# A change to a kernel

A Trainium2 kernel in Tile. Each change is traced through the code before it is run; then its result is given, and at the end why.

## The inputs

The reference program's inputs, by name, type and shape:

~~~text
L0_attn_x: float32 [8, 512, 128]
L0_attn_Wq: float32 [128, 128]
L0_attn_Wk: float32 [128, 128]
L0_attn_Wv: float32 [128, 1024]
L0_attn_Wo: float32 [1024, 128]
L0_ffn_w_gate: float32 [128, 8]
L0_ffn_c_fc: float32 [8, 128, 384]
L0_ffn_c_proj: float32 [8, 192, 128]
L1_attn_Wq: float32 [128, 128]
L1_attn_Wk: float32 [128, 128]
L1_attn_Wv: float32 [128, 128]
L1_attn_Wb: float32 [4, 128]
L1_attn_Wdec: float32 [4, 128]
L1_attn_Wmix: float32 [4, 128]
L1_attn_mix_bias: float32 [4]
L1_attn_wq_conv: float32 [128, 4]
L1_attn_wk_conv: float32 [128, 4]
L1_attn_wv_conv: float32 [128, 4]
L1_attn_onorm_w: float32 [32]
L1_attn_Wo: float32 [128, 128]
L1_ffn_wqkv: float32 [2, 128, 1536]
L1_ffn_q_scale: float32 [2, 64]
L1_ffn_k_scale: float32 [2, 64]
L1_ffn_wo: float32 [2, 512, 128]
L1_ffn_ln_g: float32 [2, 128]
L1_ffn_ln_b: float32 [2, 128]
L1_ffn_w1: float32 [2, 128, 682]
L1_ffn_b1: float32 [2, 682]
L1_ffn_w2: float32 [2, 341, 128]
L1_ffn_b2: float32 [2, 128]
~~~

## The kernel

This version passes the check below. Parts that the changes do not touch are left out, as marked.

~~~python
from contextlib import ExitStack
import numpy as np
import concourse.bass as bass
import concourse.tile as tile
from concourse import mybir
from concourse.masks import make_identity
F32 = mybir.dt.float32
F32R = mybir.dt.float32r
BF16 = mybir.dt.bfloat16
I32 = mybir.dt.int32
AF = mybir.ActivationFunctionType
ALU = mybir.AluOpType
AX = mybir.AxisListType
PSUM = bass.MemoryType.PSUM
DRAM = bass.MemoryType.DRAM
P = 128
B, T, D = 8, 512, 128
N = B * T
NT = N // P
TPB = T // P
NEG = -1.0e30
def bc(ap, axis, n):
    u = ap.unsqueeze(axis)
    shape = list(u.shape)
    shape[axis] = n
    return u.to_broadcast(shape)
def strided(ap, dims):
    return bass.AP(tensor=ap.tensor, offset=ap.offset, ap=[list(ap.ap[0])] + [list(d) for d in dims])
class Consts:
    def __init__(self, nc, pool):
        self.ident = pool.tile([P, P], F32, name="ident")
        make_identity(nc, self.ident)
        self.ones = pool.tile([P, P], F32, name="ones")
        nc.vector.memset(self.ones, 1.0)
def rsqrt(nc, pool, v, tag):
    r = pool.tile(list(v.shape), F32, name=f"rsq_{tag}", tag=f"rsq{len(v.shape)}")
    h = pool.tile(list(v.shape), F32, name=f"rsh_{tag}", tag=f"rsh{len(v.shape)}")
    nc.scalar.activation(r, v, AF.Sqrt)
    nc.vector.reciprocal(r, r)
    nc.vector.tensor_tensor(h, r, r, ALU.mult)
    nc.vector.tensor_tensor(h, h, v, ALU.mult)
    nc.vector.tensor_scalar(h, h, -0.5, 1.5, ALU.mult, ALU.add)
    nc.vector.tensor_tensor(v, r, h, ALU.mult)
def layernorm_tokens(nc, pool, src, dst, tiles, tag):
    n = len(tiles)
    t0 = tiles[0]
    st = pool.tile([P, n, nc.vector.BN_STATS_DIM], F32, name=f"lnst_{tag}", tag="lnst")
    mv = pool.tile([P, n, 2], F32, name=f"lnmv_{tag}", tag="lnmv")
# ... lines 49 to 51 left out
    rs = pool.tile([P, n], F32, name=f"lnrs_{tag}", tag="lnrs")
# ... lines 53 to 56 left out
def moe_route(nc, pool, psum, psum2, cst, xn, xnT, w_gate, tab):
    E, CAP = 8, 512
    wg = pool.tile([P, E], F32, name="wg")
    nc.sync.dma_start(out=wg, in_=w_gate)
    lg_ps = psum.tile([P, NT, E], F32, name="lg_ps", tag="w")
    for t in range(NT):
        nc.tensor.matmul(lg_ps[:, t, :], lhsT=xnT[:, t * P : (t + 1) * P], rhs=wg, start=True, stop=True)
    lg = pool.tile([P, NT, E], F32, name="lg")
    nc.vector.tensor_copy(lg, lg_ps)
    mx = pool.tile([P, NT], F32, name="r_mx")
    nc.vector.tensor_reduce(mx, lg, AX.X, ALU.max)
    p = pool.tile([P, NT, E], F32, name="r_p")
    nc.vector.tensor_tensor(p, lg, bc(mx, 2, E), ALU.subtract)
    nc.scalar.activation(p, p, AF.Exp)
    sm = pool.tile([P, NT], F32, name="r_sm")
    nc.vector.tensor_reduce(sm, p, AX.X, ALU.add)
    nc.vector.reciprocal(sm, sm)
    nc.vector.tensor_tensor(p, p, bc(sm, 2, E), ALU.mult)
    rank = pool.tile([P, NT, E], F32, name="r_rank")
    nc.vector.memset(rank, 0.0)
    tmp = pool.tile([P, NT, E], F32, name="r_tmp")
    key = lg
    nc.vector.tensor_tensor(key, lg, bc(mx, 2, E), ALU.subtract)
    nc.vector.tensor_scalar(tmp, p, float(np.finfo(np.float32).tiny), None, ALU.is_ge)
    nc.vector.tensor_tensor(key, key, tmp, ALU.mult)
# ... lines 82 to 92 left out
    msk = pool.tile([P, NT, E], F32, name="r_msk")
    nc.vector.tensor_scalar(msk, rank, 2.0, None, ALU.is_lt)
    before = pool.tile([P, P], F32, name="before")
# ... lines 96 to 100 left out
    pre_ps = psum.tile([P, NT, E], F32, name="pre_ps", tag="w")
    nc.tensor.matmul(pre_ps.rearrange("p t e -> p (t e)"), lhsT=before, rhs=mskf, start=True, stop=True)
    cnt_ps = psum2.tile([P, NT, E], F32, name="cnt_ps", tag="c")
    nc.tensor.matmul(cnt_ps.rearrange("p t e -> p (t e)"), lhsT=cst.ones, rhs=mskf, start=True, stop=True)
    cnt = pool.tile([P, NT, E], F32, name="r_cnt")
    nc.vector.tensor_copy(cnt, cnt_ps)
    inc = pool.tile([P, NT, E], F32, name="r_inc")
    for e in range(E):
        nc.vector.tensor_tensor_scan(inc[:, :, e], cst.ones[:, 0:NT], cnt[:, :, e], 0.0, ALU.mult, ALU.add)
    pos = pool.tile([P, NT, E], F32, name="r_pos")
# ... lines 111 to 115 left out
    base_i = pool.tile([P, E], I32, name="r_basei")
    nc.gpsimd.iota(base_i, [[CAP, E]], base=0, channel_multiplier=0)
    base = pool.tile([P, E], F32, name="r_base")
# ... lines 119 to 121 left out
    for k in range(2):
        nc.vector.tensor_scalar(msk, rank, float(k), None, ALU.is_equal)
        wk = pool.tile([P, NT], F32, name=f"r_w{k}")
        sl = pool.tile([P, NT], F32, name=f"r_slot{k}")
        vl = pool.tile([P, NT], F32, name=f"r_vl{k}")
# ... lines 127 to 129 left out
        off = pool.tile([P, NT], F32, name=f"r_off{k}")
        nc.vector.tensor_scalar(off, vl, -65536.0, 65536.0, ALU.mult, ALU.add)
        nc.vector.tensor_tensor(off, off, sl, ALU.add)
        si = pool.tile([P, NT], I32, name=f"r_si{k}")
        nc.vector.tensor_copy(si, off)
        nc.vector.tensor_tensor(sl, sl, vl, ALU.mult)
        gi = pool.tile([P, NT], I32, name=f"r_gi{k}")
# ... lines 137 to 149 left out
def moe_experts(nc, pool, psum, cst, tab, tab2, c_fc, c_proj, experts):
    for e in experts:
        cfc = pool.tile([P, 384], F32, name=f"cfc{e}", tag="cfc")
        nc.sync.dma_start(out=cfc, in_=c_fc[e])
        cp0 = pool.tile([P, P], F32, name=f"cp0_{e}", tag="cp0")
        nc.sync.dma_start(out=cp0, in_=c_proj[e, 0:P, :])
        cp1 = pool.tile([64, P], F32, name=f"cp1_{e}", tag="cp1")
        nc.sync.dma_start(out=cp1, in_=c_proj[e, P:192, :])
        rows = slice(e * 512, (e + 1) * 512)
        xe = pool.tile([P, 4, P], F32, name=f"xe{e}", tag="xe")
        nc.sync.dma_start(out=xe, in_=tab[rows, :].rearrange("(t p) d -> p t d", p=P))
        tp = psum.tile([P, 4, P], F32, name=f"xe_ps{e}", tag="w")
        for t in range(4):
            nc.tensor.transpose(tp[:, t, :], xe[:, t, :], cst.ident)
        xeT = pool.tile([P, 512], F32, name=f"xeT{e}", tag="xeT")
        nc.scalar.copy(xeT, tp.rearrange("p t d -> p (t d)"))
        ms = []
        for c0, n in ((0, P), (P, 64)):
            aps = psum.tile([P, 512], F32, name=f"ea{e}_{c0}", tag="w")
            nc.tensor.matmul(aps[:n], lhsT=cfc[:, c0 : c0 + n], rhs=xeT, start=True, stop=True)
            sa = pool.tile([P, 512], F32, name=f"esa{e}_{c0}", tag="esa")
            nc.scalar.activation(sa[:n], aps[:n], AF.Silu)
            gps = psum.tile([P, 512], F32, name=f"eg{e}_{c0}", tag="w")
            nc.tensor.matmul(gps[:n], lhsT=cfc[:, 192 + c0 : 192 + c0 + n], rhs=xeT, start=True, stop=True)
            m = pool.tile([P, 512], F32, name=f"em{e}_{c0}", tag=f"em{c0}")
            nc.vector.tensor_tensor(m[:n], gps[:n], sa[:n], ALU.mult)
            ms.append(m)
        ops = psum.tile([P, 4, P], F32, name=f"eo{e}", tag="w")
# ... lines 178 to 181 left out
        oe = pool.tile([P, 4, P], F32, name=f"oe{e}", tag="xe")
        nc.vector.tensor_copy(oe, ops)
        nc.scalar.dma_start(out=tab2[rows, :].rearrange("(t p) d -> p t d", p=P), in_=oe)
def moe_combine(nc, pool, tab2, wts, gidx, gate, groups):
    for q in groups:
        for t in range(4 * q, 4 * q + 4):
            gs = []
            for k in range(2):
                g = pool.tile([P, P], F32, name=f"g{k}_{t}", tag=f"g{k}")
# ... lines 191 to 203 left out
class Attn0:
    def __init__(self, nc, ctx, tc, cst, wpool, dram, zeros, ones, Wq, Wk, Wv, Wo):
        self.nc, self.cst = nc, cst
        self.wqk = wpool.tile([P, 2, P], F32, name="wqk0")
        nc.sync.dma_start(out=self.wqk[:, 0, :], in_=Wq)
        nc.sync.dma_start(out=self.wqk[:, 1, :], in_=Wk)
        self.wv = wpool.tile([P, 1024], F32, name="wv0")
        self.wo = wpool.tile([P, 8, P], F32, name="wo0")
# ... lines 212 to 218 left out
        self.mask = wpool.tile([P, 512], BF16, name="mask0")
# ... lines 220 to 229 left out
        maskT = wpool.tile([P, P], F32, name="maskT0")
# ... lines 231 to 240 left out
        self.maskT = wpool.tile([P, P], BF16, name="maskT0b")
        nc.vector.tensor_copy(self.maskT, maskT)
        self.identb = wpool.tile([P, P], BF16, name="ident0b")
        nc.vector.tensor_copy(self.identb, cst.ident)
        self.qk_d, self.m_d = [], []
        for n in range(2):
            m_d = dram.tile([2, 8, T], F32, name=f"m_d{n}")
            self.m_d.append(m_d)
            self.qk_d.append([])
            for m in range(2):
                d = dram.tile([P, 4, T], F32, name=f"qk_d{n}_{m}")
                nc.sync.dma_start(out=d[:, 3, :], in_=(zeros, ones)[m])
                self.qk_d[n].append(d)
        self.r_d = [dram.tile([2, 4 * T], F32, name=f"r_d{n}") for n in range(4)]
        self.vp = ctx.enter_context(tc.tile_pool(name="a0v", bufs=2))
        self.qk = ctx.enter_context(tc.tile_pool(name="a0qk", bufs=2))
        self.sk = ctx.enter_context(tc.tile_pool(name="a0sk", bufs=2))
        self.pt = ctx.enter_context(tc.tile_pool(name="a0pt", bufs=2))
        self.cx = ctx.enter_context(tc.tile_pool(name="a0cx", bufs=1))
        self.sm = ctx.enter_context(tc.tile_pool(name="a0sm", bufs=4))
        self.psm = ctx.enter_context(tc.tile_pool(name="a0psm", bufs=2, space=PSUM))
        self.pss = ctx.enter_context(tc.tile_pool(name="a0pss", bufs=3, space=PSUM))
        self.psc = ctx.enter_context(tc.tile_pool(name="a0psc", bufs=2, space=PSUM))
    def values(self, psum, xnT, b, hf):
        nc = self.nc
        vb = self.vp.tile([P, 4, 8, 65], F32, name=f"vb{b}_{hf}", tag="vb")
        nc.gpsimd.memset(vb[:, :, :, 64:65], 1.0)
        for t in range(4):
            ps = psum.tile([P, 512], F32, name=f"v_ps{b}_{t}_{hf}", tag="w")
            nc.tensor.matmul(
                ps,
                lhsT=xnT[:, b * T + t * P : b * T + (t + 1) * P],
                rhs=self.wv[:, hf * 512 : (hf + 1) * 512],
                start=True,
                stop=True,
            )
            nc.scalar.copy(vb[:, t, :, 0:64], ps.rearrange("p (h d) -> p h d", d=64))
        return vb
    def stack(self, psum, xnT, b):
        nc = self.nc
        self.st = []
        for m in range(2):
            hl = self.qk.tile([P, 2, T], F32R, name=f"hl{b}_{m}", tag="hl")
            ps = psum.tile([P, T], F32, name=f"qk_ps{b}_{m}", tag="w")
            nc.tensor.matmul(ps, lhsT=self.wqk[:, m, :], rhs=xnT[:, b * T : (b + 1) * T], start=True, stop=True)
            nc.scalar.copy(hl[:, 0, :], ps)
            nc.vector.tensor_tensor(hl[:, 1, :], ps, hl[:, 0, :], ALU.subtract)
            d = self.qk_d[b % 2][m]
            nc.sync.dma_start(out=d[:, m : m + 2, :], in_=hl.bitcast(F32))
            r = 2 - 2 * m
            nc.sync.dma_start(out=d[:, r, :], in_=hl[:, 0, :].bitcast(F32))
            s = self.sk.tile([P, 4, T], F32R, name=f"{'QK'[m]}S{b}", tag="QK"[m])
            nc.sync.dma_start(
                out=s.bitcast(F32), in_=d.rearrange("p r t -> (p r) t").rearrange("(g p) t -> p g t", p=P)
            )
            self.st.append(s)
        return self.st
    def maxima(self, b, g, st, mxs):
        nc = self.nc
        q, k = st
        for qb in range(4):
            w = (qb + 1) * P
            for i in range(4):
                rows = slice(32 * i, 32 * i + 32)
                s = self.psm.tile([P, 512], F32, name=f"s{b}_{g}_{qb}_{i}", tag="m")
                nc.tensor.matmul(
                    s[:, 0:w], lhsT=q[rows, g, qb * P : (qb + 1) * P], rhs=k[rows, g, 0:w], start=True, stop=True
                )
                jk = self.sm.tile([P, 512], BF16, name=f"jk{b}_{g}_{qb}_{i}", tag="jk", bufs=2)
                h = 4 * (g % 2) + i
                nc.vector.tensor_tensor_reduce(
                    jk[:, 0:w],
                    s[:, 0:w],
                    self.mask[:, 512 - w : 512],
                    1.0,
                    -3.0e38,
                    ALU.add,
                    ALU.max,
                    accum_out=mxs[:, qb, h : h + 1],
                )
    def place_maxima(self, psum, b, hf, st, mxs):
        nc, cst = self.nc, self.cst
        ps = psum.tile([8, T], F32, name=f"m_ps{b}_{hf}", tag="w")
        for qb in range(4):
            nc.tensor.transpose(ps[:, qb * P : (qb + 1) * P], mxs[:, qb, :], cst.ident)
        mh = self.qk.tile([8, 2, T], F32R, name=f"mh{b}_{hf}", tag="hl")
        nc.scalar.activation(mh[:, 0, :], ps, AF.Copy, scale=-1.0)
        nc.vector.scalar_tensor_tensor(mh[:, 1, :], ps, -1.0, mh[:, 0, :], ALU.mult, ALU.subtract)
        d = self.m_d[hf]
        nc.sync.dma_start(out=d.rearrange("s h t -> h s t"), in_=mh.bitcast(F32))
        for k in range(2):
            nc.sync.dma_start(
                out=st[0][4 * k + 3 : P : 32, 2 * hf : 2 * hf + 2].bitcast(F32),
                in_=d[k].rearrange("(g i) t -> i g t", i=4),
            )
    PTC = (0, 512, 1024, 896)
    @staticmethod
    def head(hp, e):
        return 8 * (hp // 4) + hp % 4 + 4 * e
    def probs(self, b, hp, st):
        nc = self.nc
        q, k = st
        pt = self.pt.tile([P, 2, 1280], F32, name=f"pt{b}_{hp}", tag="pt")
        sc = float(8.0**-0.5)
        def block(s, c0, e, j):
            h = self.head(hp, e)
            g, i = h // 4, h % 4
            rows = slice(32 * i, 32 * i + 32)
            w = 512 - j * P
            nc.tensor.matmul(
                s[:, c0 : c0 + w], lhsT=k[rows, g, j * P : (j + 1) * P], rhs=q[rows, g, j * P : T],
                start=True, stop=False,
            )
            nc.tensor.matmul(s[:, c0 : c0 + P], lhsT=self.identb, rhs=self.maskT, start=False, stop=True)
        for e in range(2):
            for n, js in enumerate(((0,), (1, 3))):
                s = self.pss.tile([P, 512], F32, name=f"st{b}_{hp}_{e}_{n}", tag="s")
                for j in js:
                    block(s, self.PTC[j] - 512 * n, e, j)
                nc.scalar.activation(pt[:, e, 512 * n : 512 * n + 512], s, AF.Exp, scale=sc)
        s = self.pss.tile([P, 2, 256], F32, name=f"st{b}_{hp}_2", tag="s")
        for e in range(2):
            block(s.rearrange("p e q -> p (e q)"), 256 * e, e, 2)
        nc.scalar.activation(pt[:, :, 1024:1280], s, AF.Exp, scale=sc)
        return pt
    def weigh(self, b, hp, pt, vb, U):
        nc = self.nc
        for e in range(2):
            h = self.head(hp, e)
            c = self.psc.tile([65, T], F32, name=f"c{b}_{h}", tag="c")
            for j in range(4):
                c0 = self.PTC[j]
                nc.tensor.matmul(
                    c[:, j * P : T],
                    lhsT=vb[:, j, h % 8, :],
                    rhs=pt[:, e, c0 : c0 + T - j * P],
                    start=(j == 0),
                    stop=(j == 3),
                )
            nc.scalar.copy(U[:, 2 * (hp % 2) + e, :], c)
    def normalize(self, b, quad, U):
        nc = self.nc
        d = self.r_d[quad]
        nc.sync.dma_start(out=d[0:1, :].rearrange("o (e t) -> o e t", e=4), in_=U[64:65, :, :])
        rc = self.sm.tile([P, 16], F32, name=f"rc{b}_{quad}", tag="rc")
        nc.sync.dma_start(out=rc, in_=d[0, :].rearrange("(p k) -> p k", p=P))
        nc.vector.reciprocal(rc, rc)
        nc.sync.dma_start(out=d[1, :].rearrange("(p k) -> p k", p=P), in_=rc)
        R = self.cx.tile([64, 4, T], F32, name=f"R{b}_{quad}", tag="R")
        nc.sync.dma_start(out=R, in_=d[1:2, :].rearrange("o (e t) -> o e t", e=4).to_broadcast([64, 4, T]))
        ctxT = self.cx.tile([P, 2, T], F32, name=f"ctxT{b}_{quad}", tag="ctxT", bufs=4)
        for e in range(2):
            for k in range(2):
                nc.gpsimd.tensor_tensor(
                    ctxT[64 * e : 64 * e + 64, k, :], U[0:64, 2 * k + e, :], R[:, 2 * k + e, :], ALU.mult
                )
        return ctxT
    def project(self, psum, b, ctx):
        nc = self.nc
        sps = self.psc.tile([P, 4, P], F32, name=f"so_ps{b}", tag="c")
        for t in range(4):
            for hp in range(8):
                nc.tensor.matmul(
                    sps[:, t, :],
                    lhsT=ctx[hp // 2][:, hp % 2, t * P : (t + 1) * P],
                    rhs=self.wo[:, hp, :],
                    start=(hp == 0),
                    stop=(hp == 7),
                )
        s = self.cx.tile([P, 4, P], F32, name=f"s0_{b}", tag="s0", bufs=4)
        nc.vector.tensor_copy(s, sps)
        return s
    def run(self, psum, xnT, after, extra):
        halves = [(b, hf) for b in range(B) for hf in range(2)]
        steps = [(b, hp) for b in range(B) for hp in range(8)]
        sts, mx, vbs = {}, {}, {}
        def prepare(b, hf, k):
            if k == 0:
                if hf == 0:
                    sts[b] = self.stack(psum, xnT, b)
                mx[b, hf] = self.sm.tile([P, 4, 8], F32, name=f"mxs{b}_{hf}", tag="mxs", bufs=2)
            if k in (1, 2):
                self.maxima(b, 2 * hf + k - 1, sts[b], mx[b, hf])
            if k == 2:
                self.place_maxima(psum, b, hf, sts[b], mx[b, hf])
            if k == 3:
                vbs[b, hf] = self.values(psum, xnT, b, hf)
        for k in range(4):
            prepare(0, 0, k)
        ctx = []
        pt = self.probs(0, 0, sts[0])
        for n, (b, hp) in enumerate(steps):
            cur = pt
            hn = n // 4 + 1
            if n + 1 < len(steps):
                b1, hp1 = steps[n + 1]
                pt = self.probs(b1, hp1, sts[b1])
            if hn < len(halves):
                prepare(*halves[hn], hp % 4)
            if hp % 2 == 0:
                U = self.cx.tile([65, 4, T], F32, name=f"U{b}_{hp}", tag="U", bufs=3)
            self.weigh(b, hp, cur, vbs[b, hp // 4], U)
            if hp % 2 == 1:
                ctx.append(self.normalize(b, hp // 2, U))
            if hp == 7:
                old, ctx = ctx, []
            extra(n)
            if hp == 3 and b > 0:
                after(b - 1, self.project(psum, b - 1, old))
        after(B - 1, self.project(psum, B - 1, old))
def layer0(nc, tc, cst, a, xin, x1, dram):
    with ExitStack() as ctx:
        big = ctx.enter_context(tc.tile_pool(name="l0big", bufs=1))
        psum = ctx.enter_context(tc.tile_pool(name="l0ps", bufs=1, space=PSUM))
        wp = ctx.enter_context(tc.tile_pool(name="l0w", bufs=1))
        rp = ctx.enter_context(tc.tile_pool(name="l0r", bufs=1))
        lp = ctx.enter_context(tc.tile_pool(name="l0ln", bufs=1))
        ep = ctx.enter_context(tc.tile_pool(name="l0e", bufs=1))
        gp = ctx.enter_context(tc.tile_pool(name="l0g", bufs=2))
        xn = big.tile([P, NT, D], F32, name="xn0")
        xnT = big.tile([P, N], F32, name="xnT0")
        zero = ep.tile([P, 4, P], F32, name="zero", tag="xe")
        nc.vector.memset(zero, 0.0)
        ones = ep.tile([P, T], F32, name="one", tag="xeT")
        nc.vector.memset(ones, 1.0)
        tab = dram.tile([4096, D], F32, name="tab")
        tab2 = dram.tile([4096, D], F32, name="tab2")
        for k in range(8):
            nc.gpsimd.dma_start(
                out=tab[k * 512 : (k + 1) * 512, :].rearrange("(p t) d -> p t d", p=P), in_=zero
            )
        for q in range(8):
            nc.sync.dma_start(
                out=xn[:, 4 * q : 4 * q + 4, :], in_=xin[q * T : (q + 1) * T, :].rearrange("(t p) d -> p t d", p=P)
            )
        at = Attn0(
            nc, ctx, tc, cst, wp, dram, zero.rearrange("p t d -> p (t d)"), ones,
            a["L0_attn_Wq"], a["L0_attn_Wk"], a["L0_attn_Wv"], a["L0_attn_Wo"],
        )
        def normalized(q0, q1):
            ts = list(range(4 * q0, 4 * q1))
            layernorm_tokens(nc, lp, xn, xn, ts, f"a{q0}")
            for q in range(q0, q1):
                ps = psum.tile([P, 4, P], F32, name=f"xnT_ps{q}", tag="w")
                for k in range(4):
                    nc.tensor.transpose(ps[:, k, :], xn[:, 4 * q + k, :], cst.ident)
                nc.scalar.copy(xnT[:, q * 512 : (q + 1) * 512], ps.rearrange("p k d -> p (k d)"))
        normalized(0, 1)
        gate = xn
        held = []
        moe = {}
        def extra(n):
            if n == 0:
                normalized(1, 8)
                moe["r"] = moe_route(nc, rp, psum, at.psc, cst, xn, xnT, a["L0_ffn_w_gate"], tab)
            elif 24 <= n < 32:
                moe_experts(nc, ep, psum, cst, tab, tab2, a["L0_ffn_c_fc"], a["L0_ffn_c_proj"], [n - 24])
            elif 32 <= n < 36:
                moe_combine(nc, gp, tab2, *moe["r"], gate, [2 * n - 64, 2 * n - 63])
        def after(b, s):
            held.append((b, s))
            if b < 3:
                return
            for b, s in held:
                xr = gp.tile([P, 4, D], F32, name=f"xr{b}", tag="xr", bufs=1)
                rows = slice(b * T, (b + 1) * T)
                nc.sync.dma_start(out=xr, in_=xin[rows, :].rearrange("(t p) d -> p t d", p=P))
                nc.gpsimd.tensor_tensor(s, s, gate[:, 4 * b : 4 * b + 4, :], ALU.mult)
                nc.gpsimd.tensor_tensor(xr, xr, s, ALU.add)
                nc.sync.dma_start(out=x1[rows, :].rearrange("(t p) d -> p t d", p=P), in_=xr)
            held.clear()
        at.run(psum, xnT, after, extra)
class Delta:
    def __init__(self, nc, wp, psum, cst, a):
        self.nc, self.cst = nc, cst
        self.w = wp.tile([P, 4, 392], F32, name="d_w")
        small = wp.tile([8, P], F32, name="d_small")
        nc.sync.dma_start(out=small[0:4, :], in_=a["L1_attn_Wb"])
        nc.sync.dma_start(out=small[4:8, :], in_=a["L1_attn_Wmix"])
        ps = psum.tile([P, 4, P], F32, name="dw_ps", tag="w")
        nc.tensor.transpose(ps[:, 0, 0:8], small, cst.ident[0:8, 0:8])
        nc.vector.tensor_copy(self.w[:, 3, 384:392], ps[:, 0, 0:8])
        wdec = wp.tile([4, P], F32, name="d_wdec")
        nc.sync.dma_start(out=wdec, in_=a["L1_attn_Wdec"])
        ps = psum.tile([P, 4, P], F32, name="dd_ps", tag="w")
        nc.tensor.transpose(ps[:, 0, 0:4], wdec, cst.ident[0:4, 0:4])
        self.wdec = wp.tile([P, 4, 32], F32, name="d_wdecT")
        nc.vector.tensor_copy(self.wdec, bc(ps[:, 0, 0:4], 2, 32))
        self.mixb = wp.tile([1, 4], F32, name="d_mixb")
        nc.sync.dma_start(out=self.mixb, in_=a["L1_attn_mix_bias"])
        for k, nm in enumerate("qkv"):
            nat = wp.tile([P, P], F32, name=f"d_nat{nm}", tag="d_nat", bufs=2)
            nc.sync.dma_start(out=nat, in_=a[f"L1_attn_W{nm}"])
            cw = wp.tile([P, 4], F32, name=f"d_cw{nm}", tag="d_cw", bufs=2)
            nc.sync.dma_start(out=cw, in_=a[f"L1_attn_w{nm}_conv"])
            ps = psum.tile([P, 4, P], F32, name=f"dw_ps{nm}", tag="w")
            for j in range(4):
                sc = wp.tile([P, P], F32, name=f"d_sc{nm}{j}", tag="d_sc", bufs=2)
                nc.vector.tensor_scalar(sc, nat, cw[:, j : j + 1], None, ALU.mult)
                nc.tensor.transpose(ps[:, j, :], sc, cst.ident)
            nc.vector.tensor_copy(self.w[:, :, k * P : (k + 1) * P], ps)
        nat = wp.tile([P, P], F32, name="d_nato", tag="d_nat", bufs=2)
        nc.sync.dma_start(out=nat, in_=a["L1_attn_Wo"])
        on = wp.tile([P, 1], F32, name="d_on")
        for h in range(4):
            nc.sync.dma_start(out=on[32 * h : 32 * h + 32, :], in_=a["L1_attn_onorm_w"])
        ps = psum.tile([P, 4, P], F32, name="dwo_ps", tag="w")
        nc.tensor.transpose(ps[:, 0, :], nat, cst.ident)
        self.wo = wp.tile([P, P], F32, name="d_wo")
        nc.vector.tensor_scalar(self.wo, ps[:, 0, :], on, None, ALU.mult)
        self.strict = wp.tile([P, 32], F32, name="d_strict")
        self.incl = wp.tile([P, 32], F32, name="d_incl")
        self.block = wp.tile([P, P], F32, name="d_block")
        nc.gpsimd.memset(self.strict, -1.0)
        nc.gpsimd.memset(self.incl, 1.0)
        nc.gpsimd.memset(self.block, 0.0)
        for c in range(4):
            q = slice(32 * c, 32 * c + 32)
            nc.gpsimd.affine_select(
                out=self.strict[q, :], in_=self.strict[q, :], compare_op=ALU.is_gt, fill=0.0, base=0,
                pattern=[[-1, 32]], channel_multiplier=1,
            )
            nc.gpsimd.affine_select(
                out=self.incl[q, :], in_=self.incl[q, :], compare_op=ALU.is_ge, fill=0.0, base=0,
                pattern=[[1, 32]], channel_multiplier=-1,
            )
            nc.gpsimd.memset(self.block[q, q], 1.0)
        self.zero = wp.tile([1, 512], F32, name="d_zero")
        nc.vector.memset(self.zero, 0.0)
    def group(self, tc, xp, g, s1T):
        nc, cst = self.nc, self.cst
        with ExitStack() as ctx:
            gp = ctx.enter_context(tc.tile_pool(name=f"dg{g}", bufs=1))
            self.gp = gp
            with ExitStack() as c1:
                self._prepare(tc, c1, xp, g)
            with ExitStack() as c2:
                self._scan(tc, c2, g, s1T)
    def _prepare(self, tc, ctx, xp, g):
        nc, cst, gp = self.nc, self.cst, self.gp
        sp = ctx.enter_context(tc.tile_pool(name=f"ds{g}", bufs=2))
        psum = ctx.enter_context(tc.tile_pool(name=f"dp{g}", bufs=3, space=PSUM))
        psa = ctx.enter_context(tc.tile_pool(name=f"dpa{g}", bufs=4, space=PSUM))
        qkv = gp.tile([P, 16, 384], F32, name=f"d_qkv{g}")
        bm = gp.tile([P, 16, 8], F32, name=f"d_bm{g}")
        ema = gp.tile([P, 4, 4, P], F32, name=f"d_ema{g}")
        vb = gp.tile([P, 4, 4, P], F32, name=f"d_vb{g}")
        qT = gp.tile([P, 4, T], F32, name=f"d_qT{g}")
        kT = gp.tile([P, 4, T], F32, name=f"d_kT{g}")
        kbT = gp.tile([P, 4, T], F32, name=f"d_kbT{g}")
        A2T = gp.tile([P, 64, 32], F32, name=f"d_A2T{g}")
        ss = sp.tile([P, 16, 8], F32, name=f"d_ss{g}", bufs=1)
        for bl in range(4):
            b = 4 * g + bl
            for t in range(4):
                bt = 4 * bl + t
                pr = psum.tile([P, 392], F32, name=f"d_pr{b}_{t}", tag="w")
                for j in (3, 0, 1, 2):
                    n = 392 if j == 3 else 384
                    nc.tensor.matmul(
                        pr[:, 0:n],
                        lhsT=xp[:, b, j + t * P : j + (t + 1) * P],
                        rhs=self.w[:, j, 0:n],
                        start=(j == 3),
                        stop=False,
                    )
                nc.tensor.matmul(pr[:, 388:392], lhsT=cst.ones[0:1, :], rhs=self.mixb, start=False, stop=True)
                sg = sp.tile([P, 384], F32, name=f"d_sg{b}_{t}", tag="sg")
                nc.scalar.activation(sg, pr[:, 0:384], AF.Sigmoid)
                nc.scalar.activation(bm[:, bt, :], pr[:, 384:392], AF.Sigmoid)
                nc.vector.tensor_tensor(qkv[:, bt, :], pr[:, 0:384], sg, ALU.mult)
            four = slice(4 * bl, 4 * bl + 4)
            sq = sp.tile([P, 4, 256], F32, name=f"d_sq{b}", tag="sq")
            nc.scalar.activation(sq, qkv[:, four, 0:256], AF.Square)
            nc.vector.tensor_reduce(
                ss[:, four, :], sq.rearrange("p t (h d) -> p t h d", d=32), AX.X, ALU.add
            )
            gps = psum.tile([P, T], F32, name=f"d_gps{b}", tag="w")
            nc.tensor.matmul(
                gps, lhsT=self.wdec.rearrange("p h r -> p (h r)"), rhs=xp[:, b, 3 : 3 + T], start=True, stop=True
            )
            gam = sp.tile([P, T], F32, name=f"d_gam{b}", tag="gam")
            nc.scalar.activation(gam, gps, AF.Sigmoid)
            vps = psum.tile([P, T], F32, name=f"d_vps{b}", tag="w")
            for t in range(4):
                nc.tensor.transpose(vps[:, t * P : (t + 1) * P], qkv[:, 4 * bl + t, 256:384], cst.ident)
            vg = sp.tile([P, T], F32, name=f"d_vg{b}", tag="vg")
            nc.vector.scalar_tensor_tensor(vg, gam, 1.0, vps, ALU.subtract, ALU.mult)
            em = sp.tile([P, T], F32, name=f"d_em{b}", tag="em")
            nc.vector.tensor_tensor_scan(em, gam, vg, 0.0, ALU.mult, ALU.subtract)
            eps = psum.tile([P, 4, P], F32, name=f"d_eps{b}", tag="w")
# ... lines 632 to 642 left out
        for bl in range(4):
# ... lines 644 to 647 left out
            kb = sp.tile([P, 4, P], F32, name=f"d_kb{b}", tag="kb")
# ... lines 649 to 654 left out
            for dst, src in ((qT, qkv[:, four, 0:P]), (kT, qkv[:, four, P:256]), (kbT, kb)):
                ps = psum.tile([P, 4, P], F32, name=f"d_tps{b}", tag="w")
# ... lines 657 to 659 left out
        A = gp.tile([P, 64, 32], F32, name=f"d_A{g}", tag="TT")
        for dst, lt, rt, mask in ((A, kbT, kT, self.strict), (A2T, kT, qT, self.incl)):
            banks = [psa.tile([P, 16, 32], F32, name=f"d_aps{g}_{h}", tag="a") for h in range(4)]
# ... lines 663 to 677 left out
        Ap = sp.tile([P, 2, 32, 32], F32, name=f"d_Ap{g}", bufs=1)
        Tp = sp.tile([P, 2, 32, 32], F32, name=f"d_Tp{g}", bufs=1)
# ... lines 680 to 684 left out
        for i in range(1, 32):
            for s in range(2):
                pr = sp.tile([P, 1024], F32, name=f"d_fs{g}_{i}_{s}", tag="sq")
# ... lines 688 to 692 left out
        TT = gp.tile([P, 64, 32], F32, name=f"d_TT{g}", tag="TT")
# ... lines 694 to 697 left out
    def _scan(self, tc, ctx, g, s1T):
# ... lines 699 to 704 left out
        sp = ctx.enter_context(tc.tile_pool(name=f"dz{g}", bufs=2))
        ps1 = ctx.enter_context(tc.tile_pool(name=f"dz1{g}", bufs=1, space=PSUM))
        ps2 = ctx.enter_context(tc.tile_pool(name=f"dz2{g}", bufs=2, space=PSUM))
        S_ps = ps1.tile([P, 4, P], F32, name=f"d_S{g}")
# ... lines 709 to 716 left out
        S = sp.tile([P, 4, P], F32, name=f"d_Sb{g}", tag="S")
        nc.vector.memset(S, 0.0)
        o_all = sp.tile([P, 4, 4, P], F32, name=f"d_o{g}", bufs=1)
        ms = sp.tile([P, 4, 16], F32, name=f"d_ms{g}", bufs=1)
        for t in range(4):
            O = ps2.tile([P, 4, P], F32, name=f"d_O{g}_{t}", tag="O")
            for c in range(4):
                r = slice(32 * c, 32 * c + 32)
                cols = slice(t * P + 32 * c, t * P + 32 * c + 32)
                R_ps = ps2.tile([P, 4, P], F32, name=f"d_R{g}_{t}_{c}", tag="R")
                for b in range(4):
                    nc.tensor.matmul(R_ps[r, b, :], lhsT=kbT[:, b, cols], rhs=S[:, b, :], start=True, stop=True)
                R = sp.tile([P, 4, P], F32, name=f"d_Rs{g}_{t}_{c}", tag="Rs")
                nc.vector.tensor_tensor(R[r], vb[r, :, t, :], R_ps[r], ALU.subtract)
                U_ps = ps1.tile([P, 4, P], F32, name=f"d_U{g}_{t}_{c}", tag="U")
# ... lines 732 to 737 left out
                U = sp.tile([P, 4, P], F32, name=f"d_Us{g}_{t}_{c}", tag="Us")
# ... lines 739 to 755 left out
                S = sp.tile([P, 4, P], F32, name=f"d_Sb{g}_{t}_{c}", tag="S")
                nc.vector.tensor_tensor(S, S_ps, bc(self.block, 1, 4), ALU.mult)
            dl = sp.tile([P, 4, P], F32, name=f"d_dl{g}_{t}", tag="dl")
# ... lines 759 to 762 left out
            sq = sp.tile([P, 4, P], F32, name=f"d_osq{g}_{t}", tag="osq")
# ... lines 764 to 771 left out
        for b in range(4):
            ps = ps2.tile([P, T], F32, name=f"d_oT{g}_{b}", tag="R")
            for t in range(4):
                nc.tensor.transpose(ps[:, t * P : (t + 1) * P], o_all[:, t, b, :], cst.ident)
            oT = sp.tile([P, T], F32, name=f"d_oTs{g}_{b}", tag="oT")
            nc.scalar.copy(oT, ps)
            wps = ps2.tile([P, T], F32, name=f"d_wo{g}_{b}", tag="O")
            nc.tensor.matmul(wps, lhsT=self.wo, rhs=oT, start=True, stop=True)
            nc.vector.tensor_copy(s1T[:, 4 * g + b, :], wps)
def transpose_normalized(nc, tc, cst, x1, xp):
    with ExitStack() as ctx:
        lp = ctx.enter_context(tc.tile_pool(name="t1", bufs=2))
        psum = ctx.enter_context(tc.tile_pool(name="t1ps", bufs=4, space=PSUM))
        nc.gpsimd.memset(xp[:, :, 0:3], 0.0)
        for b in range(B):
            x = lp.tile([P, 4, D], F32, name=f"x1_{b}", tag="x1")
            nc.sync.dma_start(out=x, in_=x1[b * T : (b + 1) * T, :].rearrange("(t p) d -> p t d", p=P))
            xn = lp.tile([P, 4, D], F32, name=f"xn1_{b}", tag="xn")
            layernorm_tokens(nc, lp, x, xn, list(range(4)), f"b{b}")
            ps = psum.tile([P, 4, P], F32, name=f"xp_ps{b}", tag="w")
# ... lines 792 to 794 left out
def layer1_attention(nc, tc, cst, a, xp, s1T):
    with ExitStack() as ctx:
        wp = ctx.enter_context(tc.tile_pool(name="dw", bufs=1))
        with tc.tile_pool(name="dwps", bufs=4, space=PSUM) as psum:
            dl = Delta(nc, wp, psum, cst, a)
        for g in range(2):
            dl.group(tc, xp, g, s1T)
HID = 341
HCH = ((0, P), (P, P), (2 * P, HID - 2 * P))
def rotary_tables():
    half = np.arange(0, 64, 2, dtype=np.float32)
    inv = np.float32(1.0) / np.float32(10000.0) ** (half / np.float32(64))
    t = np.arange(T, dtype=np.float32)
    fr = t[:, None] * inv[None, :]
    fr = np.concatenate([fr, fr], axis=-1).astype(np.float64)
    scale = ((half.astype(np.float64) + 25.6) / 89.6)[None, :] ** ((t - T // 2) / 32.0)[:, None].astype(np.float64)
    scale = np.concatenate([scale, scale], axis=-1)
    cos = np.cos(fr)
    sin = np.sin(fr)
    sin[:, :32] *= -1.0
    return np.stack([cos * scale, sin * scale, cos / scale, sin / scale]).astype(np.float32)
class Ffn:
    def __init__(self, nc, ctx, tc, cst, a):
        self.nc, self.cst, self.a = nc, cst, a
        self.cp = ctx.enter_context(tc.tile_pool(name="fc", bufs=1))
        self.wp = ctx.enter_context(tc.tile_pool(name="fw", bufs=1))
        self.bp = ctx.enter_context(tc.tile_pool(name="fb", bufs=2))
        self.sp = ctx.enter_context(tc.tile_pool(name="fs", bufs=2))
        self.tp = ctx.enter_context(tc.tile_pool(name="ft", bufs=4))
        self.psum = ctx.enter_context(tc.tile_pool(name="fps", bufs=2, space=PSUM))
        self.pss = ctx.enter_context(tc.tile_pool(name="fpss", bufs=3, space=PSUM))
        self.psp = ctx.enter_context(tc.tile_pool(name="fpsp", bufs=2, space=PSUM))
        self.pso = ctx.enter_context(tc.tile_pool(name="fpso", bufs=1, space=PSUM))
        self.rot = self.cp.tile([P, 4, 4, 64], F32, name="f_rot")
        nc.sync.dma_start(out=self.rot, in_=a["rotary"].rearrange("k (t p) d -> p k t d", p=P))
        self.band = self.cp.tile([P, 192], F32, name="f_band")
# ... lines 831 to 839 left out
        self.mean = self.cp.tile([P, P], F32, name="f_mean")
        nc.vector.memset(self.mean, 1.0 / D)
    def weights(self, l):
        nc, a, wp, cst = self.nc, self.a, self.wp, self.cst
        self.wqkv = wp.tile([P, 1536], F32, name=f"f_wqkv{l}", tag="wqkv")
        nc.sync.dma_start(out=self.wqkv, in_=a["L1_ffn_wqkv"][l])
        self.wo = wp.tile([P, 4, P], F32, name=f"f_wo{l}", tag="wo")
        nc.scalar.dma_start(out=self.wo, in_=a["L1_ffn_wo"][l].rearrange("(c p) d -> p c d", p=P))
        self.w1 = wp.tile([P, 2 * HID], F32, name=f"f_w1{l}", tag="w1")
        nc.sync.dma_start(out=self.w1, in_=a["L1_ffn_w1"][l])
        self.w2 = wp.tile([P, 3, P], F32, name=f"f_w2{l}", tag="w2")
        self.b1 = wp.tile([P, 6], F32, name=f"f_b1{l}", tag="b1")
# ... lines 852 to 858 left out
        cols = wp.tile([P, 3], F32, name=f"f_cols{l}", tag="cols")
# ... lines 860 to 862 left out
        for hf in range(2):
            for k, (c0, n) in enumerate(HCH):
                c1 = hf * HID + c0
                col = slice(3 * hf + k, 3 * hf + k + 1)
                ps = self.psum.tile([P, 1], F32, name=f"f_b1ps{l}_{hf}_{k}", tag="w")
                nc.tensor.matmul(ps[0:n, :], lhsT=self.w1[:, c1 : c1 + n], rhs=lb, start=True, stop=True)
                nc.vector.tensor_tensor(self.b1[0:n, col], self.b1[0:n, col], ps[0:n, :], ALU.add)
        qk = wp.tile([1, P], F32, name=f"f_qk{l}", tag="qk")
        nc.sync.dma_start(out=qk[:, 0:64], in_=a["L1_ffn_q_scale"][l])
        nc.sync.dma_start(out=qk[:, 64:128], in_=a["L1_ffn_k_scale"][l])
        ps = self.psum.tile([P, P], F32, name=f"f_qkps{l}", tag="w")
        nc.tensor.matmul(ps, lhsT=cst.ones[0:1, :], rhs=qk, start=True, stop=True)
        self.tab = wp.tile([P, 4, 4, 64], F32, name=f"f_tab{l}", tag="tab")
# ... lines 876 to 886 left out
    def add_residual(self, y, b, ps, bias=None):
        nc = self.nc
        for rows, c in ((slice(0, 64), 0), (slice(64, 128), 1)):
            d = y[rows, b, c : c + T]
            if bias is None:
                nc.vector.tensor_tensor(d, ps[rows, :], d, ALU.add)
            else:
                nc.vector.scalar_tensor_tensor(d, ps[rows, :], bias[rows, :], d, ALU.add, ALU.add)
    def attention(self, y, l):
        self.proj = {}
        self._project(y, l, 0)
        steps = [(b, t) for b in range(B) for t in range(4)]
        pend = self._scores(l, *steps[0])
        for k, (b, t) in enumerate(steps):
            if t == 1 and b + 1 < B:
                self._project(y, l, b + 1)
            cur = pend
            if k + 1 < len(steps):
                pend = self._scores(l, *steps[k + 1])
            self._values(y, l, b, t, cur)
    def _project(self, y, l, b):
        nc, cst = self.nc, self.cst
        u = f"{l}_{b}"
        q = self.bp.tile([P, 4, 512], F32, name=f"f_q{u}", tag="q")
        k = self.bp.tile([P, 4, 512], F32, name=f"f_k{u}", tag="k")
        v = self.bp.tile([P, 4, 512], F32, name=f"f_v{u}", tag="v")
        ss = self.bp.tile([P, 2, 4, 8], F32, name=f"f_ss{u}", tag="ss")
        for t in range(4):
            h = y[:, b, t * P : (t + 1) * P]
            for m, dst in enumerate((q, k)):
                ps = self.psum.tile([P, 512], F32, name=f"f_p{u}_{t}_{m}", tag="w")
                nc.tensor.matmul(ps, lhsT=h, rhs=self.wqkv[:, 512 * m : 512 * m + 512], start=True, stop=True)
                sq = self.sp.tile([P, 512], F32, name=f"f_sq{u}_{t}_{m}", tag="sq")
# ... lines 920 to 922 left out
                rc = self.sp.tile([P, 8, 64], F32, name=f"f_rc{u}_{t}_{m}", tag="rc")
                rs = self.sp.tile([P, 8, 64], F32, name=f"f_rs{u}_{t}_{m}", tag="rs")
# ... lines 925 to 934 left out
            ps = self.psum.tile([P, 512], F32, name=f"f_pv{u}_{t}", tag="w")
# ... lines 936 to 939 left out
        rq = self.bp.tile([P, 4, 8], F32, name=f"f_rq{u}", tag="rq")
        nc.vector.tensor_scalar(rq, ss[:, 0], 8.0, None, ALU.mult)
        qT = self.bp.tile([P, 4, T], F32, name=f"f_qT{u}", tag="qT")
        kT = self.bp.tile([P, 4, T], F32, name=f"f_kT{u}", tag="kT")
        for t in range(4):
            k4 = k[:, t, :].rearrange("p (h d) -> p h d", d=64)
            nc.gpsimd.tensor_tensor(k4, k4, bc(ss[:, 1, t, :], 2, 64), ALU.mult)
            for src, dst in ((q, qT), (k, kT)):
                ps = self.psum.tile([P, 4, P], F32, name=f"f_tp{u}_{t}", tag="w")
# ... lines 949 to 952 left out
    def _scores(self, l, b, t):
        nc = self.nc
        u = f"{l}_{b}"
        _, rq, qT, kT = self.proj[b]
        c0 = 64 if t == 0 else 0
        keys = slice(t * P - 64 + c0, (t + 1) * P)
        mx = self.tp.tile([P, 8], F32, name=f"f_mx{u}_{t}", tag="mx")
        sm = self.tp.tile([P, 8], F32, name=f"f_sm{u}_{t}", tag="sm")
        pr = self.sp.tile([P, 8, 192], F32, name=f"f_pr{u}_{t}", tag="pr")
        for pp in range(2):
            for s in range(2):
                sps = self.pss.tile([P, 2, 192], F32, name=f"f_s{u}_{t}_{pp}_{s}", tag="s")
# ... lines 965 to 974 left out
                for k2 in range(2):
                    hd = 2 * (2 * pp + k2) + s
                    nc.vector.tensor_tensor_reduce(
# ... lines 978 to 983 left out
                        ALU.max,
                        accum_out=mx[:, hd : hd + 1],
                    )
        nb = self.tp.tile([P, 8], F32, name=f"f_nb{u}_{t}", tag="nb")
        nc.vector.scalar_tensor_tensor(nb, mx, -1.0, rq[:, t, :], ALU.mult, ALU.mult)
        for hd in range(8):
            nc.scalar.activation(
# ... lines 991 to 994 left out
                bias=nb[:, hd : hd + 1],
                accum_out=sm[:, hd : hd + 1],
            )
        return pr, sm
    def _values(self, y, l, b, t, scored):
        nc, cst = self.nc, self.cst
        u = f"{l}_{b}"
        v = self.proj[b][0]
        pr, sm = scored
        if t == 0:
            self.oT = self.bp.tile([P, 4, T], F32, name=f"f_oT{u}", tag="oT", bufs=1)
        oT = self.oT
        nc.vector.reciprocal(sm, sm)
        ops = self.pso.tile([P, 8, 64], F32, name=f"f_o{u}_{t}", tag="o")
        for hf in range(2):
            own = self.psp.tile([P, 4, P], F32, name=f"f_own{u}_{t}_{hf}", tag="p")
            for i in range(4):
                nc.tensor.transpose(own[:, i, :], pr[:, 4 * hf + i, 64:192], cst.ident)
            pt = self.sp.tile([P, 4, P], F32, name=f"f_pt{u}_{t}_{hf}", tag="pt")
            nc.vector.tensor_copy(pt, own)
            if t > 0:
                prev = self.psp.tile([P, 4, P], F32, name=f"f_prev{u}_{t}_{hf}", tag="p")
                for i in range(4):
                    nc.tensor.transpose(prev[0:64, i, :], pr[:, 4 * hf + i, 0:64], cst.ident)
                pv = self.sp.tile([P, 4, P], F32, name=f"f_pp{u}_{t}_{hf}", tag="pp")
# ... lines 1020 to 1028 left out
        o = self.sp.tile([P, 8, 64], F32, name=f"f_os{u}_{t}", tag="os")
        nc.vector.tensor_tensor(o, ops, bc(sm, 2, 64), ALU.mult)
        ps = self.psum.tile([P, 4, P], F32, name=f"f_otp{u}_{t}", tag="w")
        of = o.rearrange("p h d -> p (h d)")
# ... lines 1033 to 1035 left out
        if t == 3:
            ps = self.psum.tile([P, T], F32, name=f"f_wops{u}", tag="w")
# ... lines 1038 to 1040 left out
    def feed_forward(self, y, l):
        nc, cst = self.nc, self.cst
        vps = self.pso.tile([P, NT], F32, name=f"f_var{l}", tag="o")
        halves = [self.bp.tile([P, 4, T], F32, name=f"f_hc{l}_{k}", tag="q") for k in range(2)]
        hcs = [halves[b // 4][:, b % 4, :] for b in range(B)]
        for b in range(B):
            h = y[:, b, 0:T]
            mps = self.psum.tile([P, T], F32, name=f"f_mps{l}_{b}", tag="w")
            nc.tensor.matmul(mps, lhsT=self.mean, rhs=h, start=True, stop=True)
            nc.vector.tensor_tensor(hcs[b], h, mps, ALU.subtract)
            sq = self.sp.tile([P, T], F32, name=f"f_hsq{l}_{b}", tag="sq")
# ... lines 1052 to 1057 left out
        rs = self.tp.tile([P, NT], F32, name=f"f_rstd{l}", tag="rstd", bufs=1)
        nc.vector.tensor_scalar(rs, vps, 1e-5, None, ALU.add)
        rsqrt(nc, self.tp, rs, f"fv{l}")
        for b in range(B):
            rps = self.psum.tile([P, T], F32, name=f"f_rps{l}_{b}", tag="w")
# ... lines 1063 to 1071 left out
            hn = self.sp.tile([P, T], F32, name=f"f_hn{l}_{b}", tag="os")
            nc.vector.scalar_tensor_tensor(hn, hcs[b], self.lg, rps, ALU.mult, ALU.mult)
            ms = []
            for k, (c0, n) in enumerate(HCH):
                gps = self.pss.tile([P, T], F32, name=f"f_g{l}_{b}_{k}", tag="s")
                nc.tensor.matmul(gps[0:n], lhsT=self.w1[:, HID + c0 : HID + c0 + n], rhs=hn, start=True, stop=True)
                gl = self.sp.tile([P, T], F32, name=f"f_gl{l}_{b}_{k}", tag="pp")
                nc.scalar.activation(gl[0:n], gps[0:n], AF.Gelu, bias=self.b1[0:n, 3 + k : 4 + k])
                aps = self.psp.tile([P, T], F32, name=f"f_a{l}_{b}_{k}", tag="p")
                nc.tensor.matmul(aps[0:n], lhsT=self.w1[:, c0 : c0 + n], rhs=hn, start=True, stop=True)
                m = self.sp.tile([P, T], F32, name=f"f_m{l}_{b}_{k}", tag=("rc", "rs", "pt")[k])
                nc.vector.scalar_tensor_tensor(
# ... lines 1084 to 1086 left out
            ps = self.psum.tile([P, T], F32, name=f"f_w2ps{l}_{b}", tag="w")
# ... lines 1088 to 1090 left out
def skew(nc, xp, y):
    nc.gpsimd.memset(y[64:128, :, 0:1], 0.0)
    nc.gpsimd.memset(y[0:64, :, T : T + 1], 0.0)
    for b in range(B):
        nc.vector.tensor_copy(y[0:64, b, 0:T], xp[0:64, b, 3 : 3 + T])
        nc.scalar.copy(y[64:128, b, 1 : T + 1], xp[64:128, b, 3 : 3 + T])
def layer1_ffn(nc, tc, cst, a, y):
    with ExitStack() as ctx:
        f = Ffn(nc, ctx, tc, cst, a)
        for l in range(2):
            f.weights(l)
            f.attention(y, l)
            f.feed_forward(y, l)
def finish(nc, tc, cst, x1, y, s1T, out):
    with ExitStack() as ctx:
        pool = ctx.enter_context(tc.tile_pool(name="fin", bufs=3))
        psum = ctx.enter_context(tc.tile_pool(name="finps", bufs=4, space=PSUM))
        for b in range(B):
            g = pool.tile([P, T + 1], F32, name=f"fin_g{b}", tag="g")
# ... lines 1110 to 1112 left out
            ps = psum.tile([P, 4, P], F32, name=f"fin_ps{b}", tag="w")
            for t in range(4):
                nc.tensor.transpose(ps[:, t, :], s1T[:, b, t * P : (t + 1) * P], cst.ident)
            o = pool.tile([P, 4, P], F32, name=f"fin_o{b}", tag="o")
# ... lines 1117 to 1119 left out
def network(tc, out, a):
    nc = tc.nc
    with ExitStack() as ctx:
        cp = ctx.enter_context(tc.tile_pool(name="const", bufs=1))
        dram = ctx.enter_context(tc.tile_pool(name="dram", bufs=1, space=DRAM))
        xin = a["L0_attn_x"].rearrange("b t d -> (b t) d")
        x1 = dram.tile([N, D], F32, name="x1")
        cst = Consts(nc, cp)
        layer0(nc, tc, cst, a, xin, x1, dram)
        yp = ctx.enter_context(tc.tile_pool(name="resid", bufs=1))
        y = yp.tile([P, B, T + 1], F32, name="y")
        s1T = yp.tile([P, B, T], F32, name="s1T")
        with tc.tile_pool(name="xp", bufs=1) as xpp:
            xp = xpp.tile([P, B, T + 3], F32, name="xp")
# ... lines 1134 to 1138 left out
_INS = [
# ... lines 1140 to 1170 left out
_COLUMNS = {
# ... lines 1172 to 1180 left out
def kernel(**inputs):
# ... lines 1182 to 1184 left out
    data = {}
    for name in _INS:
        v = np.ascontiguousarray(inputs[name])
        data[name] = v.reshape(_COLUMNS[name]) if name in _COLUMNS else v
    data["rotary"] = rotary_tables()
    arrays, aps = {}, {}
    for name, v in data.items():
        arrays[f"in_{name}_dram"] = v
        aps[name] = nc.dram_tensor(f"in_{name}_dram", v.shape, mybir.dt.from_np(v.dtype), kind="ExternalInput").ap()
    out = nc.dram_tensor("out_0_dram", (B, T, D), F32, kind="ExternalOutput").ap()
# ... lines 1195 to 1199 left out
~~~

## The check

Each version is built for the chip and then run in the instruction-level simulator with its race detector on. The run must end, and the outputs must be finite and agree with the reference within bounds. A version can fail by a data race, a semaphore race, a deadlock, NaN or inf, wrong values, a read of memory that it has not written, or a refusal by the build. The simulator fills memory that was never written with NaN and refuses most reads of bytes that still belong to an earlier tile. Tile gives a tile its slot at its first write; tiles of one tag take their slots in the order in which the code first writes them, while other ready work may be reordered; a deadlock over slots is found when the kernel is built. The race detector takes semaphore waits and drains, with what follows from them, as order. Queue order serves between TensorE's matmuls and transposes, except in the row-tile case below; on another engine it does not order a compute instruction's write after an earlier compute instruction's read, whatever the distance. It also counts as data races, when nothing orders them, two engines on one PSUM bank and 32-partition quadrant, reads included; two matmuls from different row tiles of one tiling mode into one bank and quadrant; and two Pool instructions in which different Q7 cores both read or both write the same 16 partitions, the cores being counted from each operand's start partition. A wait on an engine's compute instruction covers its earlier compute instructions. Most reads of SBUF or PSUM bytes last written under another tensor's name are refused, padding included.

## Change 1, to the kernel above

~~~diff
--- before.py
+++ after.py
@@ -411,32 +411,43 @@
         nc.vector.tensor_copy(s, sps)
         return s
     def run(self, psum, xnT, after, extra):
-        halves = [(b, hf) for b in range(B) for hf in range(2)]
         steps = [(b, hp) for b in range(B) for hp in range(8)]
         sts, mx, vbs = {}, {}, {}
-        def prepare(b, hf, k):
-            if k == 0:
-                if hf == 0:
-                    sts[b] = self.stack(psum, xnT, b)
-                mx[b, hf] = self.sm.tile([P, 4, 8], F32, name=f"mxs{b}_{hf}", tag="mxs", bufs=2)
-            if k in (1, 2):
-                self.maxima(b, 2 * hf + k - 1, sts[b], mx[b, hf])
-            if k == 2:
-                self.place_maxima(psum, b, hf, sts[b], mx[b, hf])
-            if k == 3:
-                vbs[b, hf] = self.values(psum, xnT, b, hf)
-        for k in range(4):
-            prepare(0, 0, k)
+        def stack(b):
+            sts[b] = self.stack(psum, xnT, b)
+        def maxima(b, g):
+            hf = g // 2
+            if g % 2 == 0:
+                mx[hf] = self.sm.tile([P, 4, 8], F32, name=f"mxs{b}_{hf}", tag="mxs", bufs=2)
+            self.maxima(b, g, sts[b], mx[hf])
+            if g % 2 == 1:
+                self.place_maxima(psum, b, hf, sts[b], mx[hf])
+        def values(b, hf):
+            vbs[b, hf] = self.values(psum, xnT, b, hf)
+        stack(0)
+        for g in range(2):
+            maxima(0, g)
+        values(0, 0)
         ctx = []
         pt = self.probs(0, 0, sts[0])
+        for g in range(2, 4):
+            maxima(0, g)
         for n, (b, hp) in enumerate(steps):
             cur = pt
-            hn = n // 4 + 1
             if n + 1 < len(steps):
                 b1, hp1 = steps[n + 1]
                 pt = self.probs(b1, hp1, sts[b1])
-            if hn < len(halves):
-                prepare(*halves[hn], hp % 4)
+            if hp == 1:
+                values(b, 1)
+            if hp == 0 and b > 0:
+                maxima(b, 3)
+            if b + 1 < B:
+                if hp == 0:
+                    stack(b + 1)
+                if hp in (2, 4, 6):
+                    maxima(b + 1, hp // 2 - 1)
+                if hp == 5:
+                    values(b + 1, 0)
             if hp % 2 == 0:
                 U = self.cx.tile([65, 4, T], F32, name=f"U{b}_{hp}", tag="U", bufs=3)
             self.weigh(b, hp, cur, vbs[b, hp // 4], U)
~~~

### Trace

1. Diff by hunk.
- `halves` and `prepare` go. Local `stack(b)`, `maxima(b, g)` and `values(b, hf)` replace them. They touch tags `hl`, `Q`, `K`, `mxs`, `m`, `jk`, `vb` and PSUM tag `w`, plus DRAM `qk_d` and `m_d`. The `mx` key changes from (b, hf) to hf.
- The prologue is now stack(0), maxima g=0,1, values(0,0), probs(0,0), then maxima g=2,3.
- In the loop, values(b,1) runs at hp 1 and maxima(b,3) at hp 0 for b>0. For the next batch, stack runs at hp 0, maxima g=0,1,2 at hp 2,4,6, and values(b+1,0) at hp 5. `extra(n)` keeps its place after `weigh` and `normalize`.

2. The schedule by hand.
- Prologue: batch 0 has all four maxima and both places.
- n=0: probs(0,1), stack(1), U, weigh, extra(0). n=1: values(0,1). n=2: maxima(1,0). n=4: maxima(1,1) and place hf 0. n=5: values(1,0). n=6: maxima(1,2). n=7: probs(1,0).
- n=8: probs(1,1), maxima(1,3) and place hf 1, stack(2). This pattern repeats.
- Last, n=56..63 (b=7): maxima(7,3) at hp 0 and values(7,1) at hp 1. `b + 1 < B` is false, so nothing else is prepared.

3. Does each `probs` find its maxima placed? `head(hp, e)` gives groups 0,1 for hp 0..3 and groups 2,3 for hp 4..7. probs(1,0) is traced at n=7, after place hf 0 at n=4. probs(1,4) is traced at step (1,3), after place hf 1 at (1,0). For batch 0, both places precede the loop. Closed by `maxima(b + 1, hp // 2 - 1)` at hp 4 and `maxima(b, 3)` at hp 0.

4. Could a place reach rows that a later `maxima` still needs at zero? `place_maxima` writes `st[0][4 * k + 3 : P : 32, 2 * hf : 2 * hf + 2]`. Place hf 0 touches groups 0,1 while g=2,3 remain outstanding. Place hf 1 comes after g=3. The groups are disjoint, so the raw scores stay raw.

5. Does `mx[hf]` get replaced while live? mx[1] for batch 1 is made at n=6 (g=2) and used at n=8 (g=3). The next mx[1] is made at n=14. mx[0] is made at n=2 and used at n=4. Tag `mxs` has 2 slots. Its order of first writes is (0,0),(0,1),(1,0),(1,1),(2,0); at n=10, (2,0) takes the slot of (1,0), whose last reader was the place at n=4. No wait runs backwards.

6. Slots of `Q`/`K`, with 2 buffers each. stack(1) takes the second slot. stack(2) at n=8 needs the slot of batch 0, whose last reader is probs(0,7), traced at n=6. Batch 1 is live in the other slot. In general, stack(b+1) at (b,0) follows probs(b-1,7) at (b-1,6), so there is no slot cycle.

7. Slots of `vb`, with 2 buffers. The order is (0,0), (0,1) at n=1, (1,0) at n=5, (1,1) at n=9. (1,0) needs (0,0), last read by weigh(0,3) at n=3. (1,1) needs (0,1), last read by weigh(0,7) at n=7. The first reader of (b,1) is weigh(b,4), three steps after it is made. This holds.

8. Tag `hl`, 2 slots. Before the loop: hl0, hl1, mh(0,0), mh(0,1). Then stack(1)'s pair at n=0. Each is freed by its own DMAs. `qk_d[b % 2]` and `m_d[hf]` are reused in traced order, and the dependency tracking orders their accesses. PSUM tag `w` has one slot, and each of its tiles here is evacuated before the next. No bank is added.

9. Who writes the inputs of the moved stack(1)? The read in `stack` is `rhs=xnT[:, b * T : (b + 1) * T]`. With b=1 that is columns 512..1023 of `xnT`.
- The writer is `nc.scalar.copy(xnT[:, q * 512 : (q + 1) * 512], ...)` inside `normalized`.
- Before `at.run`, only `normalized(0, 1)` is called. It has q=0 and covers columns 0..511.
- The rest is `normalized(1, 8)`, called from `extra` under `if n == 0:`.
- In the loop body for n=0, `if hp == 0: stack(b + 1)` stands above `extra(n)`. So the matmuls for `qk_ps1_0` and `qk_ps1_1` are traced before any instruction that writes columns 512..1023.

10. Could the scheduler place the writer first anyway? Dependencies follow the traced order of accesses. The later copy into `xnT` for q=1 is a write after the read by those matmuls, so it waits for them. Reordering of ready work cannot carry it ahead. The old code called stack(1) at n=4 (`hn` = 2, k = 0), after extra(0). The move to n=0 removed that order.

11. Could those bytes hold something valid? `xnT` is a single `[P, N]` tile in pool `l0big` (bufs=1). That pool is opened in `layer0` right after the constants, and no earlier printed tile filled that range. `xnT` gets its slot at the q=0 copy, and the other 3584 columns are untouched. The simulator holds NaN there. The read is of memory never written, on every schedule.

12. Consequence further on: if the run went on with NaN in the moving operand, qk_ps would be NaN, and `hl`, the stacks of batch 1 and its probabilities would carry NaN. The primary event is the unwritten read itself.

13. Other early readers of `xnT`: values(0,1) at n=1 reads columns 0..511, which are written. values(1,0) at n=5 and stack(2) at n=8 follow extra(0). Only stack(1) is early.

14. New engine-level hazards: no instruction form is new, so operands remain legal. The extra neighbours on VectorE and TensorE are the same tiles under tracked dependencies, and maxima(b,3) beside probs uses separate PSUM tags `m` and `s`. Space is unchanged, since no pool or tile size alters. The left-out parts of `moe_route` and `moe_experts` do not bear on this read.

15. Weighing: slot rotation, placement order and the `mx` key all close. One fault is certain on every schedule: at n=0 the stack of batch 1 reads columns 512..1023 of `xnT` before `normalized(1, 8)` is traced. The forecast is a failure for a read of never-written memory.

Verdict before the run: it reads memory that it has not written, or goes out of bounds (chance of passing: 3 in 100).

### Result

The version read memory that it had not written, or went out of bounds.

~~~text
RuntimeError: Attempt to read data for sbuf tensor xnT0_90 (id: 9) accessed memory that's uninitialized
~~~

## Trying a fix

Step 9 found this fault: the tensor `xnT0_90` in the message is the tile named `xnT0`, whose columns 512..1023 `stack(1)` reads ahead of `extra(0)`. A repair must trace that stack after `normalized(1, 8)`; step hp 1 does so and still precedes `maxima(b + 1, 0)` at hp 2.

~~~diff
--- before.py
+++ after.py
@@ -443,5 +443,5 @@
                 maxima(b, 3)
             if b + 1 < B:
-                if hp == 0:
+                if hp == 1:
                     stack(b + 1)
                 if hp in (2, 4, 6):
~~~

At n=1 all of `xnT` has been written in traced order, so the matmuls of `stack(1)` wait for the copies. The slots of `Q` and `K` are asked for one step later, still after the last `probs` of batch b-1, and `hl` follows the place of `maxima(b, 3)`. No tile or bank is added. The remaining risk is a second fault in the new schedule that the unwritten read hid; the printed slot orders show none. Chance of passing: 90 in 100.

The patched version passed the check.

The pass confirms that tracing `stack(b + 1)` at hp 1 cures the fault; it was not run on a chip. The patch gives up the stack's place at hp 0 in every batch, though only batch 1 lacked its input. "A repair must trace that stack after `normalized(1, 8)`" is too strong: the q=1 copy suffices, and calling `normalized(0, 2)` and then `normalized(2, 8)` is another place to mend, not run.

## Why change 1 failed

The deciding rule comes from the code and from Tile's tracked dependencies: a read waits only for writers traced before it, and a writer traced later waits for the read, so no scheduling supplies the data. Before the change, the whole of `extra(0)` stood in an earlier trip than the stack of batch 1.

A chip would be harmed too (not run): the matmul would take whatever SBUF held in place of batch 1's activations.

The trace in hindsight. Steps 9 and 10 decided it and hold. Step 11's 3584 unwritten columns recount correctly as 4096 less 512. Step 13's claim that only `stack(1)` is early holds too. The patched version keeps the new rotation of `Q`/`K`, `vb`, `mxs` and `hl`, with each stack of the loop one step later than steps 2, 6 and 8 place it, so its pass supports steps 3 to 8 in the simulator to that extent. The trace named no second fault, and the run of the patched version showed none; the failed run ended at the unwritten read, so it did not show the NaN that step 12 follows further on. Step 14 set the left-out parts of `moe_route` and `moe_experts` aside, and nothing rested on them.

To carry over. When a change moves a producer's consumer earlier in a software-pipelined loop, compare its new place with every writer of its inputs, those inside callbacks such as `extra(n)` included, and compare the exact ranges written by then.
